# A change to a kernel

A Trainium2 kernel in Tile for eight cores. Each change is traced through the code before it is run; then its result is given, and at the end why.

## The inputs

From the reference program:

~~~python
kernel_name = 'mk_adj_preln_d4_adj_r2_d3ea9e'
~~~

The reference program's inputs, by name, type and shape, before any split over the cores:

~~~text
x: bfloat16 [8, 1024, 256]
adj: bfloat16 [8, 1024, 1024]
L0_gnn_Wq_w: bfloat16 [256, 256]
L0_gnn_Wq_b: bfloat16 [256]
L0_gnn_Wk_w: bfloat16 [256, 256]
L0_gnn_Wk_b: bfloat16 [256]
L0_gnn_Wv_w: bfloat16 [256, 256]
L0_gnn_Wv_b: bfloat16 [256]
L1_gnn_w: bfloat16 [256, 256]
L2_gnn_W: bfloat16 [256, 512]
L3_gnn_Wv: bfloat16 [256, 256]
L3_gnn_bv: bfloat16 [256]
L3_gnn_aw: bfloat16 [512, 1]
L3_gnn_ab: bfloat16 [1]
L3_gnn_Wk: bfloat16 [3, 256, 256]
L3_gnn_bk: bfloat16 [3, 256]
~~~

## The kernel

This version passes the check below. Lines that stand in the diff are not repeated here, as marked.

~~~python
from concourse import mybir
from concourse.masks import make_identity
from concourse.libnrt import (
    PhysicalAddress,
    get_dma_mask_from_physical,
    logical_to_physical_core_id,
)
BF = mybir.dt.bfloat16
F32 = mybir.dt.float32
ALU = mybir.AluOpType
ACT = mybir.ActivationFunctionType
P = 128
NC = 8
D = 256
LN_EPS = 1e-5
SHARD = ("core_a", "core_b", "hbm")
def input_shard_spec():
    return {"x": (SHARD, None, None), "adj": (SHARD, None, None)}
def kernel(tc, ins, outs):
    nc = tc.nc
    out = outs[0]
    x, adj = ins["x"], ins["adj"]
    with (
        tc.sbuf_pool(name="sb", bufs=1) as sb,
        tc.sbuf_pool(name="wk", bufs=3) as wk,
        tc.psum_pool(name="ps", bufs=1) as ps,
        nc.allow_low_precision("bf16 matmul operands"),
        nc.allow_non_contiguous_dma("bias columns"),
    ):
        def mmtile(name):
            return ps.tile([P, 512], F32, name=name, tag="mm", bufs=4)
        def mmtile_bf(name):
# ... lines 33 to 344 stand in the diff
                def phys(rank, arm=arm, r=r):
                    return logical_to_physical_core_id(arm.logical - r + rank, arm.node_id_4, trn_type="TRN2")
                root = phys(0)
                if r == 0:
                    cc.wait_entry_barrier(synchronizes=[l[:] for l in land])
                    inc = sum(bin(get_dma_mask_from_physical(phys(s), root)).count("1") for s in range(1, 8))
                    for c in range(NC):
                        nc.gpsimd.dma_start(out=out[0, c * P:(c + 1) * P, :], in_=outc[c][:])
                        cc.wait_inc(cc.sems[c], inc, acquire=[land[c][:]])
                        nc.gpsimd.dma_start(out=out[1:8, c * P:(c + 1) * P, :].rearrange("r p d -> p r d"), in_=land[c][:, 1:8, :])
                else:
                    pa = PhysicalAddress.from_phys(root, node_id=arm.node_id_4)
                    mask = get_dma_mask_from_physical(arm.pa.phys, root)
                    for c in range(NC):
                        cc.remote_dma(land[c][:, r, :], outc[c][:], remote_sem=cc.sems[c], pid=pa.pnc, routing_id=pa.rid, dma_engine_mask=mask)
~~~

## The check

Each version is built for the chip and then run in the instruction-level simulator with its race detector on. The run must end, and the outputs must be finite and agree with the reference within bounds. A version can fail by a data race, a semaphore race, a deadlock, NaN or inf, wrong values, a read of memory that it has not written, or a refusal by the build. The simulator fills memory that was never written with NaN and refuses most reads of bytes that still belong to an earlier tile. Tile gives a tile its slot at its first write; tiles of one tag take their slots in the order in which the code first writes them, while other ready work may be reordered; a deadlock over slots is found when the kernel is built.

## Change 1, to the kernel above

~~~diff
--- before.py
+++ after.py
@@ -33,312 +33,476 @@
             return ps.tile([P, 1024], BF, name=name, tag="mm", bufs=4)
         def acctile(name, w=512):
             return ps.tile([P, w], F32, name=name, tag="acc", bufs=4)
+        V, S, G, T, SY = nc.vector, nc.scalar, nc.gpsimd, nc.tensor, nc.sync
+        S.preload_act_table_set("natural_log_exp_and_others")
+        order = tc.manual_schedule()
+        order.__enter__()
         xin = sb.tile([P, NC, D], BF, name="xin")
         xr = x[0].rearrange("(c p) d -> p c d", p=P)
-        for g in range(2):
-            nc.sync.dma_start(out=xin[:, 4 * g:4 * g + 4, :], in_=xr[:, 4 * g:4 * g + 4, :])
         wq = sb.tile([P, 2, 257], BF, name="wq")
         wkk = sb.tile([P, 2, D], BF, name="wkk")
         bkc = sb.tile([P, 2], BF, name="bkc")
-        nc.scalar.dma_start(out=wq[:, :, 0:256], in_=ins["L0_gnn_Wq_w"][:].rearrange("(o p) d -> p o d", p=P))
-        nc.scalar.dma_start(out=wkk[:], in_=ins["L0_gnn_Wk_w"][:].rearrange("(o p) d -> p o d", p=P))
+        adjn = [sb.tile([P, 1024], BF, name=f"adjn{c}") for c in range(NC)]
+        wv = sb.tile([P, 2, D], BF, name="wv")
+        bvb = sb.tile([P, D], BF, name="bvb")
+        SY.dma_start(out=xin[:, 0:4, :], in_=xr[:, 0:4, :])
+        S.dma_start(out=wq[:, :, 0:256], in_=ins["L0_gnn_Wq_w"][:].rearrange("(o p) d -> p o d", p=P))
+        S.dma_start(out=wkk[:], in_=ins["L0_gnn_Wk_w"][:].rearrange("(o p) d -> p o d", p=P))
+        SY.dma_start(out=xin[:, 4:8, :], in_=xr[:, 4:8, :])
+        for c in range(4):
+            SY.dma_start(out=adjn[c][:], in_=adj[0, c * P:(c + 1) * P, :])
+        SY.dma_start(out=wv[:], in_=ins["L0_gnn_Wv_w"][:].rearrange("(o p) d -> p o d", p=P))
+        SY.dma_start(out=bvb[:], in_=ins["L0_gnn_Wv_b"][:].unsqueeze(0).to_broadcast([P, D]))
+        for c in range(4, NC):
+            SY.dma_start(out=adjn[c][:], in_=adj[0, c * P:(c + 1) * P, :])
         ident = sb.tile([P, P], BF, name="ident")
         make_identity(nc, ident[:])
-        nc.gpsimd.dma_start(out=wq[:, :, 256], in_=ins["L0_gnn_Wq_b"][:].rearrange("(o p) -> p o", p=P))
-        nc.gpsimd.dma_start(out=bkc[:], in_=ins["L0_gnn_Wk_b"][:].rearrange("(o p) -> p o", p=P))
-        adjn = [sb.tile([P, 1024], BF, name=f"adjn{c}") for c in range(NC)]
-        for c in range(NC):
-            nc.sync.dma_start(out=adjn[c][:], in_=adj[0, c * P:(c + 1) * P, :])
-        wv = sb.tile([P, 2, D], BF, name="wv")
-        nc.gpsimd.dma_start(out=wv[:], in_=ins["L0_gnn_Wv_w"][:].rearrange("(o p) d -> p o d", p=P))
-        bvb = sb.tile([P, D], BF, name="bvb")
-        nc.gpsimd.dma_start(out=bvb[:], in_=ins["L0_gnn_Wv_b"][:].unsqueeze(0).to_broadcast([P, D]))
+        G.dma_start(out=wq[:, :, 256], in_=ins["L0_gnn_Wq_b"][:].rearrange("(o p) -> p o", p=P))
+        G.dma_start(out=bkc[:], in_=ins["L0_gnn_Wk_b"][:].rearrange("(o p) -> p o", p=P))
         w1 = sb.tile([P, 2, D], BF, name="w1")
-        nc.gpsimd.dma_start(out=w1[:], in_=ins["L1_gnn_w"][:].rearrange("(f p) o -> p f o", p=P))
+        SY.dma_start(out=w1[:], in_=ins["L1_gnn_w"][:].rearrange("(f p) o -> p f o", p=P))
         w2 = sb.tile([P, 2, 512], BF, name="w2")
-        nc.gpsimd.dma_start(out=w2[:], in_=ins["L2_gnn_W"][:].rearrange("(o p) f -> p o f", p=P))
-        wv3 = sb.tile([P, 2, D], BF, name="wv3")
-        nc.gpsimd.dma_start(out=wv3[:], in_=ins["L3_gnn_Wv"][:].rearrange("(f p) o -> p f o", p=P))
-        awb = sb.tile([P, 512], BF, name="awb")
-        nc.gpsimd.dma_start(out=awb[:], in_=ins["L3_gnn_aw"][:, :].rearrange("a b -> b a").to_broadcast([P, 512]))
-        bv3b = sb.tile([P, D], BF, name="bv3b")
-        nc.gpsimd.dma_start(out=bv3b[:], in_=ins["L3_gnn_bv"][:].unsqueeze(0).to_broadcast([P, D]))
-        abb = sb.tile([P, 1], BF, name="abb")
-        nc.gpsimd.dma_start(out=abb[:], in_=ins["L3_gnn_ab"][:].unsqueeze(0).to_broadcast([P, 1]))
+        SY.dma_start(out=w2[:], in_=ins["L2_gnn_W"][:].rearrange("(o p) f -> p o f", p=P))
         wk3 = sb.tile([P, 3, 2, D], BF, name="wk3")
-        for k in range(3):
-            nc.gpsimd.dma_start(out=wk3[:, k], in_=ins["L3_gnn_Wk"][k].rearrange("(f p) o -> p f o", p=P))
-        bk3 = sb.tile([P, 3, D], BF, name="bk3")
-        for k in range(3):
-            nc.gpsimd.dma_start(out=bk3[:, k], in_=ins["L3_gnn_bk"][k:k + 1].to_broadcast([P, D]))
-        def ln_pair(xa, c0, h, tag):
+        SY.dma_start(out=wk3[:].rearrange("p k f o -> p (k f) o"), in_=ins["L3_gnn_Wk"][:].rearrange("k (f p) o -> p (k f) o", p=P))
+        epsc = sb.tile([P, 1], F32, name="epsc")
+        V.memset(epsc[:], LN_EPS)
+        ones = sb.tile([P, P], BF, name="ones")
+        V.memset(ones[:], 1.0)
+        vaug = sb.tile([P, NC, 257], BF, name="vaug")
+        V.memset(vaug[:, :, 256:257], 1.0)
+        g2 = sb.tile([P, NC, 257], BF, name="g2")
+        V.memset(g2[:, :, 256:257], 1.0)
+        def stats(xa, c0, tag):
             st = wk.tile([P, 2, 6], F32, name=f"st{tag}", tag="st")
             mv = wk.tile([P, 2, 2], F32, name=f"mv{tag}", tag="mv")
             for k in range(2):
-                nc.vector.bn_stats(out=st[:, k, :], in_=xa[:, c0 + k, :])
-                nc.vector.bn_aggr(out=mv[:, k, :], in_=st[:, k, :])
+                V.bn_stats(out=st[:, k, :], in_=xa[:, c0 + k, :])
+                V.bn_aggr(out=mv[:, k, :], in_=st[:, k, :])
             rstd = wk.tile([P, 2], F32, name=f"rstd{tag}", tag="rstd")
             lnv = wk.tile([P, 2], F32, name=f"lnv{tag}", tag="lnv")
-            nc.scalar.activation(out=lnv[:], in_=mv[:, :, 1], func=ACT.Ln, bias=epsc[:], scale=1.0)
-            nc.scalar.activation(out=rstd[:], in_=lnv[:], func=ACT.Exp, scale=-0.5)
+            S.activation(out=lnv[:], in_=mv[:, :, 1], func=ACT.Ln, bias=epsc[:], scale=1.0)
+            S.activation(out=rstd[:], in_=lnv[:], func=ACT.Exp, scale=-0.5)
+            return mv, rstd
+        def norm(xa, c0, h, tag):
+            mv, rstd = stats(xa, c0, tag)
             nmr = wk.tile([P, 2], F32, name=f"nmr{tag}", tag="nmr")
-            nc.vector.scalar_tensor_tensor(out=nmr[:], in0=mv[:, :, 0], scalar=-1.0, in1=rstd[:], op0=ALU.mult, op1=ALU.mult)
-            for k in range(2):
-                nc.scalar.activation(out=h[:, c0 + k, :], in_=xa[:, c0 + k, :], func=ACT.Relu, bias=nmr[:, k:k + 1], scale=rstd[:, k:k + 1])
-        epsc = sb.tile([P, 1], F32, name="epsc")
-        nc.vector.memset(epsc[:], LN_EPS)
+            G.scalar_tensor_tensor(out=nmr[:], in0=mv[:, :, 0], scalar=-1.0, in1=rstd[:], op0=ALU.mult, op1=ALU.mult)
+            for k in range(2):
+                S.activation(out=h[:, c0 + k, :], in_=xa[:, c0 + k, :], func=ACT.Relu, bias=nmr[:, k:k + 1], scale=rstd[:, k:k + 1])
         h0 = sb.tile([P, NC, D], BF, name="h0", tag="h", bufs=2)
-        for g in range(4):
-            ln_pair(xin, 2 * g, h0, f"a{g}")
-        def transpose_half(h, hT, half, ev):
-            pt = mmtile_bf(f"pt{half}")
+        h0T = sb.tile([P, 2, 1024], BF, name="h0T", tag="hT", bufs=2)
+        def norm0(c0):
+            mv, rstd = stats(xin, c0, f"a{c0}")
+            return lambda: [V.tensor_scalar(out=h0[:, c0 + k, :], in0=xin[:, c0 + k, :], scalar1=mv[:, k, 0:1], scalar2=rstd[:, k:k + 1], op0=ALU.subtract, op1=ALU.mult) for k in range(2)]
+        def tr(h, c0, n, name):
+            pt = mmtile_bf(name)
             for d in range(2):
+                for k in range(n):
+                    T.transpose(out=pt[:, (d * n + k) * P:(d * n + k + 1) * P], in_=h[:, c0 + k, d * P:(d + 1) * P], identity=ident[:])
+            return pt[:, 0:2 * n * P].rearrange("p (d n) -> p d n", d=2)
+        mt = sb.tile([P, 2, D], BF, name="mt")
+        qk = sb.tile([P, 2], BF, name="qk")
+        wvt = sb.tile([P, 2, D], BF, name="wvt")
+        kb = sb.tile([P, 2], F32, name="kb")
+        kpT = sb.tile([P, 2, 1024], BF, name="kpT")
+        tk = sb.tile([P, NC], F32, name="tk")
+        x0b = sb.tile([P, NC, D], F32, name="x0b", tag="xa")
+        x1 = sb.tile([P, NC, D], F32, name="x1", tag="xb")
+        h1 = sb.tile([P, NC, D], BF, name="h1", tag="h", bufs=2)
+        adjT = [[sb.tile([P, 2, 512], BF, name=f"adjT{half}_{q}") for q in range(4)] for half in range(2)]
+        def aT(mc, half):
+            return adjT[half][mc // 2][:, mc % 2, :]
+        def tr_adj(half, q, eng, acc=False):
+            pa = ps.tile([P, 1024], BF, name=f"pa{half}{q}", tag="acc", bufs=4) if acc else mmtile_bf(f"pa{half}{q}")
+            for m in range(2):
+                mc = 2 * q + m
                 for k in range(4):
-                    nc.tensor.transpose(out=pt[:, d * 512 + k * P:d * 512 + (k + 1) * P], in_=h[:, half * 4 + k, d * P:(d + 1) * P], identity=ident[:])
-            src = pt[:].rearrange("p (d n) -> p d n", d=2)
-            dst = hT[:, :, half * 512:(half + 1) * 512]
-            if ev == "v":
-                nc.vector.tensor_copy(out=dst, in_=src)
+                    T.transpose(out=pa[:, m * 512 + k * P:m * 512 + (k + 1) * P], in_=adjn[half * 4 + k][:, mc * P:(mc + 1) * P], identity=ident[:])
+            src = pa[:].rearrange("p (m n) -> p m n", m=2)
+            if eng == "v":
+                V.tensor_copy(out=adjT[half][q][:], in_=src)
             else:
-                nc.scalar.copy(out=dst, in_=src)
-        mt = sb.tile([P, 2, D], BF, name="mt")
-        wvt = sb.tile([P, 2, 257], BF, name="wvt")
-        kb = sb.tile([P, 2], F32, name="kb")
+                S.copy(out=adjT[half][q][:], in_=src)
+        def kprime(half, eng):
+            for i in range(2):
+                pkp = mmtile(f"pkp{half}{i}")
+                for d in range(2):
+                    T.matmul(pkp[:], lhsT=mt[:, d, i * P:(i + 1) * P], rhs=h0T[:, d, half * 512:(half + 1) * 512], start=(d == 0), stop=(d == 1))
+                dst = kpT[:, i, half * 512:(half + 1) * 512]
+                if eng[i] == "v":
+                    V.tensor_scalar(out=dst, in0=pkp[:], scalar1=kb[:, i:i + 1], scalar2=None, op0=ALU.add)
+                else:
+                    S.activation(out=dst, in_=pkp[:], func=ACT.Identity, bias=kb[:, i:i + 1], scale=1.0)
+        def keybias(half):
+            pq = mmtile(f"pq{half}")
+            for c in range(4):
+                for d in range(2):
+                    cc = half * 4 + c
+                    T.matmul(pq[:, c:c + 1], lhsT=h0T[:, d, cc * P:(cc + 1) * P], rhs=qk[:, d:d + 1], start=(d == 0), stop=(d == 1))
+            V.tensor_copy(out=tk[:, half * 4:half * 4 + 4], in_=pq[:, 0:4])
+        def values(pr, eng):
+            pv = mmtile(f"pv{pr}")
+            for k in range(2):
+                c = 2 * pr + k
+                for d in range(2):
+                    T.matmul(pv[:, k * 256:(k + 1) * 256], lhsT=h0T[:, d, c * P:(c + 1) * P], rhs=wvt[:, d, :], start=(d == 0), stop=(d == 1))
+            src = pv[:].rearrange("p (c d) -> p c d", c=2)
+            if eng == "v":
+                V.tensor_copy(out=vaug[:, 2 * pr:2 * pr + 2, 0:256], in_=src)
+            else:
+                S.copy(out=vaug[:, 2 * pr:2 * pr + 2, 0:256], in_=src)
+        wT = {}
+        po = {}
+        def score(half, k):
+            pst = mmtile(f"ps{half}{k}")
+            for d in range(2):
+                T.matmul(pst[:], lhsT=kpT[:, d, k * P:(k + 1) * P], rhs=h0T[:, d, half * 512:(half + 1) * 512], start=(d == 0), stop=(d == 1))
+            ex = wk.tile([P, 512], BF, name=f"ex{half}{k}", tag="ex")
+            S.activation(out=ex[:], in_=pst[:], func=ACT.Exp, bias=tk[:, k:k + 1], scale=1.0)
+            w = wk.tile([P, 512], BF, name=f"w{half}{k}", tag="w", bufs=6)
+            V.tensor_tensor(out=w[:], in0=ex[:], in1=aT(k, half), op=ALU.mult)
+            wT[half, k] = w
+        def pv_mm(half, i, k):
+            if (half, i) not in po:
+                po[half, i] = acctile(f"po{half}{i}", 257)
+            T.matmul(po[half, i][:], lhsT=wT[half, k][:, i * P:(i + 1) * P], rhs=vaug[:, k, :], start=(k == 0), stop=(k == NC - 1))
+        def pv(half, k):
+            for i in range(4):
+                pv_mm(half, i, k)
+        def epi0(half, i):
+            c = half * 4 + i
+            rs = wk.tile([P, 1], F32, name=f"rs{c}", tag="rs")
+            V.reciprocal(out=rs[:], in_=po[half, i][:, 256:257])
+            V.scalar_tensor_tensor(out=x1[:, c, :], in0=po[half, i][:, 0:256], scalar=rs[:], in1=x0b[:, c, :], op0=ALU.mult, op1=ALU.add)
+        n0, n2 = norm0(0), norm0(2)
         for i in range(2):
             pm = mmtile(f"pm{i}")
             for o in range(2):
-                nc.tensor.matmul(pm[:, 0:257], lhsT=wkk[:, o, i * P:(i + 1) * P], rhs=wq[:, o, :], start=(o == 0), stop=(o == 1))
-            nc.vector.tensor_copy(out=mt[:, i, :], in_=pm[:, 0:256])
-            nc.vector.tensor_copy(out=wvt[:, i, 256:257], in_=pm[:, 256:257])
+                T.matmul(pm[:, 0:257], lhsT=wkk[:, o, i * P:(i + 1) * P], rhs=wq[:, o, :], start=(o == 0), stop=(o == 1))
+            S.copy(out=mt[:, i, :], in_=pm[:, 0:256])
+            S.copy(out=qk[:, i:i + 1], in_=pm[:, 256:257])
         pk = mmtile("pk")
         for i in range(2):
             for o in range(2):
-                nc.tensor.matmul(pk[:, i:i + 1], lhsT=wq[:, o, i * P:(i + 1) * P], rhs=bkc[:, o:o + 1], start=(o == 0), stop=(o == 1))
-        nc.vector.tensor_copy(out=kb[:], in_=pk[:, 0:2])
-        h0T = sb.tile([P, 2, 1024], BF, name="h0T", tag="hT", bufs=2)
-        transpose_half(h0, h0T, 0, "v")
-        transpose_half(h0, h0T, 1, "v")
-        kpT = sb.tile([P, 2, 1024], BF, name="kpT")
-        for half in range(2):
-            for i in range(2):
-                pkp = mmtile(f"pkp{half}{i}")
-                for d in range(2):
-                    nc.tensor.matmul(pkp[:], lhsT=mt[:, d, i * P:(i + 1) * P], rhs=h0T[:, d, half * 512:(half + 1) * 512], start=(d == 0), stop=(d == 1))
-                nc.scalar.activation(out=kpT[:, i, half * 512:(half + 1) * 512], in_=pkp[:], func=ACT.Identity, bias=kb[:, i:i + 1], scale=1.0)
+                T.matmul(pk[:, i:i + 1], lhsT=wq[:, o, i * P:(i + 1) * P], rhs=bkc[:, o:o + 1], start=(o == 0), stop=(o == 1))
+        S.copy(out=kb[:], in_=pk[:, 0:2])
+        n0()
+        n2()
+        def h0_tr(half):
+            src = tr(h0, 4 * half, 4, f"pt{half}")
+            V.tensor_scalar(out=h0T[:, 0, half * 512:(half + 1) * 512], in0=src[:, 0, :], scalar1=0.0, scalar2=None, op0=ALU.max)
+            S.activation(out=h0T[:, 1, half * 512:(half + 1) * 512], in_=src[:, 1, :], func=ACT.Relu)
+        h0_tr(0)
+        kprime(0, "vs")
+        keybias(0)
         pvw = mmtile_bf("pvw")
         for o in range(2):
             for d in range(2):
-                nc.tensor.transpose(out=pvw[:, d * 256 + o * P:d * 256 + (o + 1) * P], in_=wv[:, o, d * P:(d + 1) * P], identity=ident[:])
-        nc.vector.tensor_copy(out=wvt[:, :, 0:256], in_=pvw[:, 0:512].rearrange("p (d o) -> p d o", d=2))
-        adjT = [[sb.tile([P, 2, 512], BF, name=f"adjT{half}_{q}") for q in range(4)] for half in range(2)]
-        def aT(mc, half):
-            return adjT[half][mc // 2][:, mc % 2, :]
-        def adj_transpose(half):
-            for q in range(4):
-                pa = mmtile_bf(f"pa{half}{q}")
-                for mm in range(2):
-                    mc = 2 * q + mm
-                    for k in range(4):
-                        nc.tensor.transpose(out=pa[:, mm * 512 + k * P:mm * 512 + (k + 1) * P], in_=adjn[half * 4 + k][:, mc * P:(mc + 1) * P], identity=ident[:])
-                if q % 2:
-                    nc.scalar.copy(out=adjT[half][q][:], in_=pa[:].rearrange("p (m n) -> p m n", m=2))
-                else:
-                    nc.vector.tensor_copy(out=adjT[half][q][:], in_=pa[:].rearrange("p (m n) -> p m n", m=2))
-        adj_transpose(0)
-        vaug = sb.tile([P, NC, 257], BF, name="vaug")
-        nc.vector.memset(vaug[:, :, 256:257], 1.0)
-        tk = sb.tile([P, NC], F32, name="tk")
+                T.transpose(out=pvw[:, d * 256 + o * P:d * 256 + (o + 1) * P], in_=wv[:, o, d * P:(d + 1) * P], identity=ident[:])
+        tr_adj(0, 0, "v", acc=True)
+        score(0, 0)
+        S.copy(out=wvt[:], in_=pvw[:, 0:512].rearrange("p (d o) -> p d o", d=2))
+        n4, n6 = norm0(4), norm0(6)
+        n4()
+        n6()
+        score(0, 1)
+        tr_adj(0, 1, "v", acc=True)
+        values(0, "s")
+        h0_tr(1)
+        score(0, 2)
         for c in range(NC):
-            pv = mmtile(f"pv{c}")
-            for d in range(2):
-                nc.tensor.matmul(pv[:, 0:257], lhsT=h0T[:, d, c * P:(c + 1) * P], rhs=wvt[:, d, :], start=(d == 0), stop=(d == 1))
-            nc.vector.tensor_copy(out=vaug[:, c, 0:256], in_=pv[:, 0:256])
-            nc.vector.tensor_copy(out=tk[:, c:c + 1], in_=pv[:, 256:257])
-        x0b = sb.tile([P, NC, D], F32, name="x0b", tag="xa")
-        for c in range(NC):
-            nc.gpsimd.tensor_tensor(out=x0b[:, c, :], in0=xin[:, c, :], in1=bvb[:], op=ALU.add)
-        deg = sb.tile([P, NC], F32, name="deg")
-        scr = sb.tile([P, 1024], BF, name="scr")
-        x1 = sb.tile([P, NC, D], F32, name="x1", tag="xb")
-        h1 = sb.tile([P, NC, D], BF, name="h1", tag="h", bufs=2)
-        adj_done = False
-        for half in range(2):
-            if half == 1:
-                adj_transpose(1)
-            po = [acctile(f"po{half}{i}", 257) for i in range(4)]
-            wT = []
-            for k in range(NC):
-                pst = mmtile(f"ps{half}{k}")
-                for d in range(2):
-                    nc.tensor.matmul(pst[:], lhsT=kpT[:, d, k * P:(k + 1) * P], rhs=h0T[:, d, half * 512:(half + 1) * 512], start=(d == 0), stop=(d == 1))
-                ex = wk.tile([P, 512], BF, name=f"ex{half}{k}", tag="ex")
-                nc.scalar.activation(out=ex[:], in_=pst[:], func=ACT.Exp, bias=tk[:, k:k + 1], scale=1.0)
-                w = wk.tile([P, 512], BF, name=f"w{half}{k}", tag="w", bufs=4)
-                nc.vector.tensor_tensor(out=w[:], in0=ex[:], in1=aT(k, half), op=ALU.mult)
-                wT.append(w)
-                for i in range(4):
-                    nc.tensor.matmul(po[i][:], lhsT=w[:, i * P:(i + 1) * P], rhs=vaug[:, k, :], start=(k == 0), stop=(k == NC - 1))
-            for i in range(4):
-                c = half * 4 + i
-                rs = wk.tile([P, 1], F32, name=f"rs{c}", tag="rs")
-                nc.vector.reciprocal(out=rs[:], in_=po[i][:, 256:257])
-                nc.vector.scalar_tensor_tensor(out=x1[:, c, :], in0=po[i][:, 0:256], scalar=rs[:], in1=x0b[:, c, :], op0=ALU.mult, op1=ALU.add)
-                if i % 2:
-                    ln_pair(x1, c - 1, h1, f"b{c}")
-        def agg_half_mm(acc, h, half, mcs):
+            G.tensor_tensor(out=x0b[:, c, :], in0=xin[:, c, :], in1=bvb[:], op=ALU.add)
+        kprime(1, "vs")
+        tr_adj(0, 2, "v", acc=True)
+        score(0, 3)
+        keybias(1)
+        values(1, "s")
+        tr_adj(0, 3, "v", acc=True)
+        pv(0, 0)
+        score(0, 4)
+        values(2, "v")
+        pv(0, 1)
+        score(0, 5)
+        pv(0, 2)
+        values(3, "v")
+        pv(0, 3)
+        score(0, 6)
+        pv(0, 4)
+        score(0, 7)
+        pv(0, 5)
+        tr_adj(1, 0, "v")
+        pv(0, 6)
+        score(1, 0)
+        pv(0, 7)
+        tr_adj(1, 1, "s")
+        score(1, 1)
+        epi0(0, 0)
+        epi0(0, 1)
+        score(1, 2)
+        epi0(0, 2)
+        epi0(0, 3)
+        pv(1, 0)
+        tr_adj(1, 2, "s")
+        score(1, 3)
+        pv(1, 1)
+        norm(x1, 0, h1, "b0")
+        score(1, 4)
+        pv(1, 2)
+        tr_adj(1, 3, "v")
+        score(1, 5)
+        pv(1, 3)
+        norm(x1, 2, h1, "b2")
+        score(1, 6)
+        pv(1, 4)
+        score(1, 7)
+        degb = sb.tile([P, 1024], F32, name="degb")
+        pdeg = {}
+        def deg_mm(half, mcs):
+            if half not in pdeg:
+                pdeg[half] = mmtile(f"pdeg{half}")
+            for mc in mcs:
+                T.matmul(pdeg[half][:], lhsT=ones[:], rhs=aT(mc, half), start=(mc == 0), stop=(mc == NC - 1))
+        def deg_ev(half):
+            sl = degb[:, half * 512:(half + 1) * 512]
+            V.tensor_scalar(out=sl, in0=pdeg[half][:], scalar1=1e-6, scalar2=None, op0=ALU.max)
+            V.reciprocal(out=sl, in_=sl)
+        deg_mm(0, range(0, 4))
+        for i in range(4):
+            for k in range(5, NC):
+                pv_mm(1, i, k)
+            if i < 2:
+                epi0(1, i)
+        norm(x1, 4, h1, "b4")
+        for i in range(2, 4):
+            epi0(1, i)
+        norm(x1, 6, h1, "b6")
+        def agg(acc, h, half, mcs):
             for mc in mcs:
                 for f in range(2):
-                    nc.tensor.matmul(acc[half][f][:], lhsT=h[:, mc, f * P:(f + 1) * P], rhs=aT(mc, half), start=(mc == 0), stop=(mc == NC - 1))
-        for c in range(NC):
-            nc.scalar.activation(out=scr[:], in_=adjn[c][:], func=ACT.Copy, accum_out=deg[:, c:c + 1])
+                    T.matmul(acc[half][f][:], lhsT=h[:, mc, f * P:(f + 1) * P], rhs=aT(mc, half), start=(mc == 0), stop=(mc == NC - 1))
         x2 = sb.tile([P, NC, D], F32, name="x2", tag="xa")
         h2 = sb.tile([P, NC, D], BF, name="h2", tag="h", bufs=2)
         acc = [[acctile(f"ag1{half}{f}") for f in range(2)] for half in range(2)]
-        agg_half_mm(acc, h1, 0, range(0, 4))
-        agg_half_mm(acc, h1, 1, range(0, 4))
-        agg_half_mm(acc, h1, 0, range(4, 8))
-        agg_half_mm(acc, h1, 1, range(4, 8))
-        for half in range(2):
+        ags = {}
+        def ev1(half):
             ag = wk.tile([P, 2, 512], BF, name=f"ag1s{half}", tag="ag", bufs=2)
-            nc.scalar.copy(out=ag[:, 0, :], in_=acc[half][0][:])
-            nc.vector.tensor_copy(out=ag[:, 1, :], in_=acc[half][1][:])
-            for pr in range(2):
-                pw = mmtile(f"pw1{half}{pr}")
-                for k in range(2):
-                    for f in range(2):
-                        nc.tensor.matmul(pw[:, k * 256:(k + 1) * 256], lhsT=ag[:, f, (2 * pr + k) * P:(2 * pr + k + 1) * P], rhs=w1[:, f, :], start=(f == 0), stop=(f == 1))
-                c0 = half * 4 + pr * 2
-                nc.vector.tensor_tensor(out=x2[:, c0:c0 + 2, :], in0=pw[:].rearrange("p (c d) -> p c d", c=2), in1=x1[:, c0:c0 + 2, :], op=ALU.add)
-                ln_pair(x2, c0, h2, f"c{c0}")
-        rdeg = sb.tile([P, NC], F32, name="rdeg")
-        nc.vector.tensor_scalar(out=rdeg[:], in0=deg[:], scalar1=1e-6, scalar2=None, op0=ALU.max)
-        nc.vector.reciprocal(out=rdeg[:], in_=rdeg[:])
-        ones = sb.tile([P, P], BF, name="ones")
-        nc.vector.memset(ones[:], 1.0)
-        rdb = sb.tile([P, 1024], F32, name="rdb")
-        for half in range(2):
-            prd = mmtile(f"prd{half}")
-            for k in range(4):
-                dg = wk.tile([P, P], BF, name=f"dg{half}{k}", tag="dg")
-                c = half * 4 + k
-                nc.vector.tensor_scalar(out=dg[:], in0=ident[:], scalar1=rdeg[:, c:c + 1], scalar2=None, op0=ALU.mult)
-                nc.tensor.matmul(prd[:, k * P:(k + 1) * P], lhsT=ones[:], rhs=dg[:], start=True, stop=True)
-            nc.vector.tensor_copy(out=rdb[:, half * 512:(half + 1) * 512], in_=prd[:])
+            S.copy(out=ag[:, 0, :], in_=acc[half][0][:])
+            V.tensor_copy(out=ag[:, 1, :], in_=acc[half][1][:])
+            ags[half] = ag
+        def out1(half, pr):
+            ag = ags[half]
+            pw = mmtile(f"pw1{half}{pr}")
+            for k in range(2):
+                for f in range(2):
+                    T.matmul(pw[:, k * 256:(k + 1) * 256], lhsT=ag[:, f, (2 * pr + k) * P:(2 * pr + k + 1) * P], rhs=w1[:, f, :], start=(f == 0), stop=(f == 1))
+            c0 = half * 4 + pr * 2
+            V.tensor_tensor(out=x2[:, c0:c0 + 2, :], in0=pw[:].rearrange("p (c d) -> p c d", c=2), in1=x1[:, c0:c0 + 2, :], op=ALU.add)
+            norm(x2, c0, h2, f"c{c0}")
+        agg(acc, h1, 0, range(0, 4))
+        deg_mm(0, range(4, 8))
+        deg_ev(0)
+        agg(acc, h1, 1, range(0, 4))
+        u = sb.tile([P, 2, 2], F32, name="u")
+        uscr = sb.tile([P, D], F32, name="uscr")
+        ub = sb.tile([P, 2], F32, name="ub")
+        ubs = sb.tile([P, 3], F32, name="ubs")
+        usm = sb.tile([P, 2, 4], BF, name="usm")
+        u2b = sb.tile([P, 2, P], BF, name="u2b")
+        bks = sb.tile([P, D], F32, name="bks")
+        wv3 = sb.tile([P, 2, D], BF, name="wv3")
+        awb = sb.tile([P, 512], BF, name="awb")
+        bv3b = sb.tile([P, D], BF, name="bv3b")
+        abb = sb.tile([P, 1], BF, name="abb")
+        bk3 = sb.tile([P, 3, D], BF, name="bk3")
+        G.dma_start(out=wv3[:], in_=ins["L3_gnn_Wv"][:].rearrange("(f p) o -> p f o", p=P))
+        G.dma_start(out=awb[:], in_=ins["L3_gnn_aw"][:, :].rearrange("a b -> b a").to_broadcast([P, 512]))
+        G.dma_start(out=bv3b[:], in_=ins["L3_gnn_bv"][:].unsqueeze(0).to_broadcast([P, D]))
+        G.dma_start(out=abb[:], in_=ins["L3_gnn_ab"][:].unsqueeze(0).to_broadcast([P, 1]))
+        for k in range(3):
+            G.dma_start(out=bk3[:, k], in_=ins["L3_gnn_bk"][k:k + 1].to_broadcast([P, D]))
+        G.tensor_tensor(out=bks[:], in0=bk3[:, 0, :], in1=bk3[:, 1, :], op=ALU.add)
+        G.tensor_tensor(out=bks[:], in0=bks[:], in1=bk3[:, 2, :], op=ALU.add)
+        def uprod():
+            for f in range(2):
+                for a in range(2):
+                    V.scalar_tensor_tensor(out=uscr[:], in0=wv3[:, f, :], scalar=1.0, in1=awb[:, a * 256:(a + 1) * 256], op0=ALU.mult, op1=ALU.mult, accum_out=u[:, f, a:a + 1])
+            for a in range(2):
+                V.scalar_tensor_tensor(out=uscr[:], in0=bv3b[:], scalar=1.0, in1=awb[:, a * 256:(a + 1) * 256], op0=ALU.mult, op1=ALU.mult, accum_out=ub[:, a:a + 1])
+            V.tensor_tensor(out=ub[:, 1:2], in0=ub[:, 1:2], in1=abb[:], op=ALU.add)
+            V.tensor_scalar(out=ubs[:, 0:1], in0=ub[:, 0:1], scalar1=0.2, scalar2=None, op0=ALU.mult)
+            V.tensor_scalar(out=ubs[:, 1:2], in0=ub[:, 1:2], scalar1=0.8, scalar2=None, op0=ALU.mult)
+            V.tensor_scalar(out=ubs[:, 2:3], in0=ub[:, 1:2], scalar1=-0.2, scalar2=-27.631021, op0=ALU.mult, op1=ALU.add)
+            for f in range(2):
+                V.tensor_copy(out=usm[:, f, 0:2], in_=u[:, f, :])
+                V.tensor_tensor(out=usm[:, f, 2:4], in0=u[:, f, :], in1=usm[:, f, 0:2], op=ALU.subtract)
+                V.tensor_scalar(out=u2b[:, f, :], in0=ones[:], scalar1=u[:, f, 1:2], scalar2=None, op0=ALU.mult)
+        uprod()
+        agg(acc, h1, 0, range(4, 8))
+        ev1(0)
+        agg(acc, h1, 1, range(4, 6))
+        out1(0, 0)
+        out1(0, 1)
+        agg(acc, h1, 1, range(6, 8))
+        ev1(1)
+        deg_mm(1, range(0, 8))
+        out1(1, 0)
+        deg_ev(1)
+        out1(1, 1)
         w2t = sb.tile([P, 4, D], BF, name="w2t")
         pw2 = mmtile_bf("pw2")
         for f in range(4):
             for o in range(2):
-                nc.tensor.transpose(out=pw2[:, f * 256 + o * P:f * 256 + (o + 1) * P], in_=w2[:, o, f * P:(f + 1) * P], identity=ident[:])
-        nc.vector.tensor_copy(out=w2t[:], in_=pw2[:].rearrange("p (f o) -> p f o", f=4))
+                T.transpose(out=pw2[:, f * 256 + o * P:f * 256 + (o + 1) * P], in_=w2[:, o, f * P:(f + 1) * P], identity=ident[:])
+        S.copy(out=w2t[:], in_=pw2[:].rearrange("p (f o) -> p f o", f=4))
         x3 = sb.tile([P, NC, D], F32, name="x3", tag="xb")
         h3 = sb.tile([P, NC, D], BF, name="h3", tag="h", bufs=2)
         h2T = sb.tile([P, 2, 1024], BF, name="h2T", tag="hT", bufs=2)
         acc = [[acctile(f"ag2{half}{f}") for f in range(2)] for half in range(2)]
-        agg_half_mm(acc, h2, 0, range(0, 4))
-        agg_half_mm(acc, h2, 1, range(0, 4))
-        transpose_half(h2, h2T, 0, "s")
-        agg_half_mm(acc, h2, 0, range(4, 8))
-        agg_half_mm(acc, h2, 1, range(4, 8))
-        transpose_half(h2, h2T, 1, "s")
-        for half in range(2):
+        pw = {}
+        def ev2(half):
             ag = wk.tile([P, 2, 512], BF, name=f"ag2s{half}", tag="ag", bufs=2)
             for f in range(2):
-                nc.vector.tensor_tensor(out=ag[:, f, :], in0=acc[half][f][:], in1=rdb[:, half * 512:(half + 1) * 512], op=ALU.mult)
-            for pr in range(2):
-                pw = mmtile(f"pw2{half}{pr}")
-                for k in range(2):
-                    cc = half * 4 + pr * 2 + k
-                    sl = pw[:, k * 256:(k + 1) * 256]
-                    for f in range(2):
-                        nc.tensor.matmul(sl, lhsT=h2T[:, f, cc * P:(cc + 1) * P], rhs=w2t[:, f, :], start=(f == 0), stop=False)
-                    for f in range(2):
-                        nc.tensor.matmul(sl, lhsT=ag[:, f, (2 * pr + k) * P:(2 * pr + k + 1) * P], rhs=w2t[:, 2 + f, :], start=False, stop=(f == 1))
-                c0 = half * 4 + pr * 2
-                nc.vector.scalar_tensor_tensor(out=x3[:, c0:c0 + 2, :], in0=pw[:].rearrange("p (c d) -> p c d", c=2), scalar=0.0, in1=x2[:, c0:c0 + 2, :], op0=ALU.max, op1=ALU.add)
-                ln_pair(x3, c0, h3, f"d{c0}")
-        u = sb.tile([P, 2, 2], F32, name="u")
-        uscr = sb.tile([P, D], F32, name="uscr")
-        for f in range(2):
-            for a in range(2):
-                nc.vector.scalar_tensor_tensor(out=uscr[:], in0=wv3[:, f, :], scalar=1.0, in1=awb[:, a * 256:(a + 1) * 256], op0=ALU.mult, op1=ALU.mult, accum_out=u[:, f, a:a + 1])
-        ub = sb.tile([P, 2], F32, name="ub")
-        for a in range(2):
-            nc.vector.scalar_tensor_tensor(out=uscr[:], in0=bv3b[:], scalar=1.0, in1=awb[:, a * 256:(a + 1) * 256], op0=ALU.mult, op1=ALU.mult, accum_out=ub[:, a:a + 1])
-        nc.vector.tensor_tensor(out=ub[:, 1:2], in0=ub[:, 1:2], in1=abb[:], op=ALU.add)
-        ubs = sb.tile([P, 3], F32, name="ubs")
-        nc.vector.tensor_scalar(out=ubs[:, 0:1], in0=ub[:, 0:1], scalar1=0.2, scalar2=None, op0=ALU.mult)
-        nc.vector.tensor_scalar(out=ubs[:, 1:2], in0=ub[:, 1:2], scalar1=0.8, scalar2=None, op0=ALU.mult)
-        nc.vector.tensor_scalar(out=ubs[:, 2:3], in0=ub[:, 1:2], scalar1=-0.2, scalar2=-27.631021, op0=ALU.mult, op1=ALU.add)
-        usm = sb.tile([P, 2, 4], BF, name="usm")
-        u2b = sb.tile([P, 2, P], BF, name="u2b")
-        for f in range(2):
-            nc.vector.tensor_copy(out=usm[:, f, 0:2], in_=u[:, f, :])
-            nc.vector.tensor_tensor(out=usm[:, f, 2:4], in0=u[:, f, :], in1=usm[:, f, 0:2], op=ALU.subtract)
-            nc.vector.tensor_scalar(out=u2b[:, f, :], in0=ones[:], scalar1=u[:, f, 1:2], scalar2=None, op0=ALU.mult)
-        bks = sb.tile([P, D], F32, name="bks")
-        nc.gpsimd.tensor_tensor(out=bks[:], in0=bk3[:, 0, :], in1=bk3[:, 1, :], op=ALU.add)
-        nc.gpsimd.tensor_tensor(out=bks[:], in0=bks[:], in1=bk3[:, 2, :], op=ALU.add)
+                V.tensor_tensor(out=ag[:, f, :], in0=acc[half][f][:], in1=degb[:, half * 512:(half + 1) * 512], op=ALU.mult)
+            ags[half] = ag
+        def self2(p):
+            pw[p] = mmtile(f"pw2{p}")
+            for k in range(2):
+                cc = 2 * p + k
+                for f in range(2):
+                    T.matmul(pw[p][:, k * 256:(k + 1) * 256], lhsT=h2T[:, f, cc * P:(cc + 1) * P], rhs=w2t[:, f, :], start=(k == 0 and f == 0), stop=False, skip_group_check=True)
+        def out2(p):
+            for k in range(2):
+                i = 2 * (p % 2) + k
+                for f in range(2):
+                    T.matmul(pw[p][:, k * 256:(k + 1) * 256], lhsT=ags[p // 2][:, f, i * P:(i + 1) * P], rhs=w2t[:, 2 + f, :], start=False, stop=(f == 1), skip_group_check=True)
+            c0 = 2 * p
+            V.scalar_tensor_tensor(out=x3[:, c0:c0 + 2, :], in0=pw[p][:].rearrange("p (c d) -> p c d", c=2), scalar=0.0, in1=x2[:, c0:c0 + 2, :], op0=ALU.max, op1=ALU.add)
+            norm(x3, c0, h3, f"d{c0}")
+        def h2_tr(half):
+            src = tr(h2, 4 * half, 4, f"ph2{half}")
+            S.copy(out=h2T[:, :, half * 512:(half + 1) * 512], in_=src)
+        for p in range(2):
+            agg(acc, h2, 0, range(2 * p, 2 * p + 2))
+            agg(acc, h2, 1, range(2 * p, 2 * p + 2))
+        h2_tr(0)
+        agg(acc, h2, 0, range(4, 8))
+        ev2(0)
+        agg(acc, h2, 1, range(4, 6))
+        h2_tr(1)
+        self2(0)
+        self2(1)
+        agg(acc, h2, 1, range(6, 8))
+        ev2(1)
+        out2(0)
+        out2(1)
+        self2(2)
+        self2(3)
+        out2(2)
+        out2(3)
         h3T = sb.tile([P, 2, 1024], BF, name="h3T", tag="hT", bufs=2)
         gB = sb.tile([P, 1024], BF, name="gB")
-        psc = ps.tile([P, NC, 4], F32, name="psc", tag="mm", bufs=4)
-        for half in range(2):
-            transpose_half(h3, h3T, half, "v")
-            pg = mmtile(f"pg{half}")
-            for f in range(2):
-                nc.tensor.matmul(pg[:], lhsT=u2b[:, f, :], rhs=h3T[:, f, half * 512:(half + 1) * 512], start=(f == 0), stop=(f == 1))
-            nc.scalar.activation(out=gB[:, half * 512:(half + 1) * 512], in_=pg[:], func=ACT.Exp, bias=ubs[:, 1:2], scale=0.8)
-        for c in range(NC):
-            for f in range(2):
-                nc.tensor.matmul(psc[:, c, :], lhsT=h3T[:, f, c * P:(c + 1) * P], rhs=usm[:, f, :], start=(f == 0), stop=(f == 1))
         scs = sb.tile([P, NC, 2], F32, name="scs")
         sct = sb.tile([P, NC, 4], F32, name="sct")
-        nc.vector.tensor_copy(out=sct[:], in_=psc[:])
-        nc.vector.tensor_tensor(out=scs[:], in0=sct[:, :, 0:2], in1=sct[:, :, 2:4], op=ALU.add)
         e1 = sb.tile([P, NC], F32, name="e1")
         e2 = sb.tile([P, NC], F32, name="e2")
         epi = sb.tile([P, NC], F32, name="epi")
-        nc.scalar.activation(out=e1[:], in_=scs[:, :, 0], func=ACT.Exp, bias=ub[:, 0:1], scale=1.0)
-        nc.scalar.activation(out=e2[:], in_=scs[:, :, 0], func=ACT.Exp, bias=ubs[:, 0:1], scale=0.2)
-        nc.scalar.activation(out=epi[:], in_=scs[:, :, 1], func=ACT.Exp, bias=ubs[:, 2:3], scale=-0.2)
-        alT = [[sb.tile([P, 512], BF, name=f"al{half}_{j}") for j in range(NC)] for half in range(2)]
-        for half in range(2):
-            for j in range(NC):
-                t = wk.tile([P, 512], BF, name=f"t{half}{j}", tag="ex")
-                nc.vector.tensor_scalar(out=t[:], in0=gB[:, half * 512:(half + 1) * 512], scalar1=e1[:, j:j + 1], scalar2=e2[:, j:j + 1], op0=ALU.mult, op1=ALU.max)
-                nc.vector.tensor_tensor(out=alT[half][j][:], in0=t[:], in1=aT(j, half), op=ALU.mult)
-        g2 = sb.tile([P, NC, 257], BF, name="g2")
-        nc.vector.memset(g2[:, :, 256:257], 1.0)
         z1 = sb.tile([P, NC, D], F32, name="z1", tag="xa")
-        for c in range(NC):
-            pz = mmtile(f"pz{c}")
-            for k in range(2):
-                for f in range(2):
-                    nc.tensor.matmul(pz[:, k * 256:(k + 1) * 256], lhsT=h3T[:, f, c * P:(c + 1) * P], rhs=wk3[:, 2 - k, f, :], start=(f == 0), stop=(f == 1))
-            nc.scalar.copy(out=g2[:, c, 0:256], in_=pz[:, 0:256])
-            nc.scalar.copy(out=z1[:, c, :], in_=pz[:, 256:512])
         rsx = sb.tile([P, NC], F32, name="rsx")
         y = sb.tile([P, NC, D], BF, name="y")
-        for c in range(NC):
-            pt1 = acctile(f"pt1{c}", 257)
-            for j in range(NC):
-                nc.tensor.matmul(pt1[:], lhsT=alT[c // 4][j][:, (c % 4) * P:(c % 4 + 1) * P], rhs=g2[:, j, :], start=(j == 0), stop=(j == NC - 1))
-            nc.vector.tensor_tensor(out=rsx[:, c:c + 1], in0=pt1[:, 256:257], in1=epi[:, c:c + 1], op=ALU.add)
-            nc.vector.reciprocal(out=rsx[:, c:c + 1], in_=rsx[:, c:c + 1])
-            nc.vector.scalar_tensor_tensor(out=y[:, c, :], in0=pt1[:, 0:256], scalar=rsx[:, c:c + 1], in1=z1[:, c, :], op0=ALU.mult, op1=ALU.add)
+        alT = [[sb.tile([P, 512], BF, name=f"al{half}_{j}") for j in range(NC)] for half in range(2)]
+        def h3_tr(p):
+            src = tr(h3, 2 * p, 2, f"ph3{p}")
+            V.tensor_copy(out=h3T[:, :, p * 256:(p + 1) * 256], in_=src)
+        def rowfac(half):
+            pg = mmtile(f"pg{half}")
+            for f in range(2):
+                T.matmul(pg[:], lhsT=u2b[:, f, :], rhs=h3T[:, f, half * 512:(half + 1) * 512], start=(f == 0), stop=(f == 1))
+            S.activation(out=gB[:, half * 512:(half + 1) * 512], in_=pg[:], func=ACT.Exp, bias=ubs[:, 1:2], scale=0.8)
+        def colfac(half):
+            psc = ps.tile([P, 4, 4], F32, name=f"psc{half}", tag="mm", bufs=4)
+            sl = slice(half * 4, half * 4 + 4)
+            for c in range(4):
+                for f in range(2):
+                    cc = half * 4 + c
+                    T.matmul(psc[:, c, :], lhsT=h3T[:, f, cc * P:(cc + 1) * P], rhs=usm[:, f, :], start=(f == 0), stop=(f == 1))
+            V.tensor_copy(out=sct[:, sl, :], in_=psc[:])
+            V.tensor_tensor(out=scs[:, sl, :], in0=sct[:, sl, 0:2], in1=sct[:, sl, 2:4], op=ALU.add)
+            S.activation(out=e1[:, sl], in_=scs[:, sl, 0], func=ACT.Exp, bias=ub[:, 0:1], scale=1.0)
+            S.activation(out=e2[:, sl], in_=scs[:, sl, 0], func=ACT.Exp, bias=ubs[:, 0:1], scale=0.2)
+            S.activation(out=epi[:, sl], in_=scs[:, sl, 1], func=ACT.Exp, bias=ubs[:, 2:3], scale=-0.2)
+        def alpha(half, j):
+            t = wk.tile([P, 512], BF, name=f"t{half}{j}", tag="ex")
+            V.tensor_scalar(out=t[:], in0=gB[:, half * 512:(half + 1) * 512], scalar1=e1[:, j:j + 1], scalar2=e2[:, j:j + 1], op0=ALU.mult, op1=ALU.max)
+            V.tensor_tensor(out=alT[half][j][:], in0=t[:], in1=aT(j, half), op=ALU.mult)
+        def zprod(c):
+            pz = mmtile(f"pz{c}")
+            for k in range(2):
+                for f in range(2):
+                    T.matmul(pz[:, k * 256:(k + 1) * 256], lhsT=h3T[:, f, c * P:(c + 1) * P], rhs=wk3[:, 2 - k, f, :], start=(f == 0), stop=(f == 1))
+            S.copy(out=g2[:, c, 0:256], in_=pz[:, 0:256])
+            S.copy(out=z1[:, c, :], in_=pz[:, 256:512])
+        pt1 = {}
+        def hop1(c, js):
+            if c not in pt1:
+                pt1[c] = acctile(f"pt1{c}", 257)
+            for j in js:
+                T.matmul(pt1[c][:], lhsT=alT[c // 4][j][:, (c % 4) * P:(c % 4 + 1) * P], rhs=g2[:, j, :], start=(j == 0), stop=(j == NC - 1))
+        def yrow(c):
+            V.tensor_tensor(out=rsx[:, c:c + 1], in0=pt1[c][:, 256:257], in1=epi[:, c:c + 1], op=ALU.add)
+            V.reciprocal(out=rsx[:, c:c + 1], in_=rsx[:, c:c + 1])
+            V.scalar_tensor_tensor(out=y[:, c, :], in0=pt1[c][:, 0:256], scalar=rsx[:, c:c + 1], in1=z1[:, c, :], op0=ALU.mult, op1=ALU.add)
+        h3_tr(0)
+        h3_tr(1)
+        colfac(0)
+        rowfac(0)
+        zprod(0)
+        zprod(1)
+        for j in range(4):
+            alpha(0, j)
+        zprod(2)
+        h3_tr(2)
+        zprod(3)
+        h3_tr(3)
+        colfac(1)
+        rowfac(1)
+        for j in range(4, 8):
+            alpha(0, j)
+        for j in range(4):
+            zprod(4 + j)
+            for c in range(4):
+                hop1(c, [j])
+        for j in range(4, 8):
+            for c in range(4):
+                hop1(c, [j])
+        for j in range(8):
+            alpha(1, j)
+            if j >= 4:
+                yrow(j - 4)
+        for c in range(4, 8):
+            hop1(c, range(8))
+            yrow(c)
         outc = [sb.tile([P, D], BF, name=f"outc{c}") for c in range(NC)]
         land = [sb.tile([P, 8, D], BF, name=f"land{c}") for c in range(NC)]
-        for c in range(NC):
+        z0 = {}
+        def zlast(c):
             pz = mmtile(f"pzz{c}")
             for f in range(2):
-                nc.tensor.matmul(pz[:, 0:256], lhsT=h3T[:, f, c * P:(c + 1) * P], rhs=wk3[:, 0, f, :], start=(f == 0), stop=(f == 1))
-            z0 = wk.tile([P, D], F32, name=f"z0{c}", tag="z0")
-            nc.vector.tensor_tensor(out=z0[:], in0=pz[:, 0:256], in1=bks[:], op=ALU.add)
+                T.matmul(pz[:, 0:256], lhsT=h3T[:, f, c * P:(c + 1) * P], rhs=wk3[:, 0, f, :], start=(f == 0), stop=(f == 1))
+            z0[c] = wk.tile([P, D], F32, name=f"z0{c}", tag="z0")
+            V.tensor_tensor(out=z0[c][:], in0=pz[:, 0:256], in1=bks[:], op=ALU.add)
+        zlast(0)
+        zlast(1)
+        for c in range(NC):
             pt2 = acctile(f"pt2{c}", 256)
             for j in range(NC):
-                nc.tensor.matmul(pt2[:], lhsT=alT[c // 4][j][:, (c % 4) * P:(c % 4 + 1) * P], rhs=y[:, j, :], start=(j == 0), stop=(j == NC - 1))
+                T.matmul(pt2[:], lhsT=alT[c // 4][j][:, (c % 4) * P:(c % 4 + 1) * P], rhs=y[:, j, :], start=(j == 0), stop=(j == NC - 1))
+            if c + 2 < NC:
+                zlast(c + 2)
             hh = wk.tile([P, D], F32, name=f"hh{c}", tag="hh")
-            nc.vector.scalar_tensor_tensor(out=hh[:], in0=pt2[:], scalar=rsx[:, c:c + 1], in1=z0[:], op0=ALU.mult, op1=ALU.add)
-            nc.vector.scalar_tensor_tensor(out=outc[c][:], in0=hh[:], scalar=0.0, in1=x3[:, c, :], op0=ALU.max, op1=ALU.add)
+            V.scalar_tensor_tensor(out=hh[:], in0=pt2[:], scalar=rsx[:, c:c + 1], in1=z0[c][:], op0=ALU.mult, op1=ALU.add)
+            V.scalar_tensor_tensor(out=outc[c][:], in0=hh[:], scalar=0.0, in1=x3[:, c, :], op0=ALU.max, op1=ALU.add)
+        order.__exit__(None, None, None)
         with tc.collective(replica_groups=[list(range(8))], shared_outs=[l[:] for l in land], sems=NC) as cc:
             for arm in tc.SwitchCoreId([mybir.EngineType.Pool]):
                 r = arm.logical % 8
~~~

### Trace

1. The hunk in order.
   - Short engine names, `S.preload_act_table_set(...)`, and `order = tc.manual_schedule()` entered by hand and closed before the collective.
   - Loads move from the Pool queue to the SP queue; `wk3` becomes one DMA.
   - `ones`, `vaug[...,256]`, `g2[...,256]` are set early.
   - `ln_pair` splits into `stats`/`norm`/`norm0`; `nmr` moves to Pool; the ReLU of `h0` moves to the PSUM evacuation.
   - `wvt` loses column 256, which becomes `qk`; `tk` comes from `keybias`.
   - Adjacency transposes of half 0 use tag `acc`; tag `w` goes from 4 to 6 buffers; attention is software-pipelined.
   - Degrees come from `ones` matmuls into `pdeg`, then `degb`.
   - `self2`/`out2` split one accumulation with `skip_group_check=True`.
   - `zprod`, `hop1`, `yrow`, `zlast` reorder the last layer.

2. Under a fixed order, a slot deadlock needs a tile's first write to precede, in code, or to share one instruction with, an access of the tile `bufs` places earlier. Tag `acc` (4 banks): pa00..pa03, each copied out inside `tr_adj`; then po00..po03 at `pv(0, 0)`, after the last copy. `po10` is first written at `pv(1, 0)`, below `epi0(0, 3)`, which reads the last of the old four. ag1 follows `epi0(1, 3)`; ag2 follows `ev1(1)`; pt10..pt13 follow `ev2(1)`. pt14 needs pt10, read by `yrow(0)` at j=4 of the alpha loop, earlier in code. pt20 needs pt14, read by `yrow(4)`. The ring always advances.

3. Tag `mm` (4 banks). Could a long-lived tile block it? `pvw` is written, then ps00, then `S.copy(out=wvt[:]...)` reads it: one tile in between. `pdeg0` opens before the last `pv_mm` and closes at `deg_ev(0)`; only `acc` tiles are written between. `pdeg1` has pw110 between it and `deg_ev(1)`. In layer 2 the order is ph20, ph21, pw20, pw21, then `out2(0)`, `out2(1)`, then pw22, pw23; pw22 takes ph20's bank, read long before. Eight banks in all, each tile at most 2 KiB.

4. Tag `w`, 6 slots. Number the tiles 8*half+k. Tile 6, `score(0, 6)`, needs tile 0, whose last reader is `pv(0, 0)`, earlier. Tile 10, `score(1, 2)`, needs tile 4: `pv(0, 4)` is earlier. Tile 15, `score(1, 7)`, needs tile 9: `pv(1, 1)` is earlier. Tiles 13..15 remain for `range(5, NC)`. `ex` has 3 slots and each is read by the next Vector line.

5. `norm0` keeps `mv` and `rstd` for a later lambda, with 3 slots. a0 and a2 are live, then `n0()`, `n2()`; a4 is the third and a6 reuses a0's slot, already read. The lambda binds per call, so the right `c0` is used. `z0` has 3 slots: at c=1, `zlast(3)` needs z00's slot, and its reader ran in trip 0; live are 1, 2, 3. Trip 5 makes z07 with 5, 6, 7 live.

6. One-slot and two-slot tags. `xa`: x0b is last read in `epi0(1, 3)`, x2 first written in `out1(0, 0)`; x2 last read in `out2(3)`, z1 first written in `zprod(0)`. `xb`: x1 last read in `out1(1, 1)`, x3 first written in `out2(0)`. `h`: h2 needs h0 (read last in `h0_tr(1)`), h3 needs h1 (last aggregation before `ev1(1)`). `hT`: h3T needs h0T, last read in `score(1, 7)`.

7. Is anything read before its writer in code? `score(0, 0)` needs kpT chunk 0, `tk[:,0]` and adjT[0][0]: `kprime(0)`, `keybias(0)`, `tr_adj(0, 0)` precede it. `score(0, 4)` needs the second half of keys, `keybias(1)` and q=2: all precede. `score(1, 2)` needs `tr_adj(1, 1)`, `score(1, 4)` needs `tr_adj(1, 2)`, `score(1, 6)` needs `tr_adj(1, 3)`: each is above. `pv(0, 4)` needs `values(2)`, `pv(0, 6)` needs `values(3)`: present. `values(0)` follows the `wvt` copy. `alpha(0, 4)` follows `colfac(1)`; `hop1(c, [7])` follows `zprod(7)`; `alpha(1, 0)` follows `rowfac(1)`. No read lacks its writer.

8. `self2` sets `start=(k == 0 and f == 0)`; columns 256..511 begin with start false. Do they add onto stale data? The Trainium skill's page on PSUM says the first matmul's flag clears the written bits of the whole 2 KiB bank on the quadrants written, and a later matmul onto clear bits overwrites. All 128 partitions are written, so k=1, f=0 overwrites and f=1 adds. `out2` then adds to both halves with no start; no start falls in that bank between, since pw21 owns another bank. The sum is right, and is read after all eight matmuls.

9. Other groups in one bank: `pq`, `psc`, `pv`, `pw1`, `pz` finish one column range before the next start, so cleared bits lose no data. `po`, `pdeg` and `pt1` each own a bank, so interleaving across them is harmless.

10. Two engines on one bank: `h0_tr` has Vector read `src[:, 0, :]` and Scalar `src[:, 1, :]` of the same pt bank. The skill's PSUM page makes a simultaneous read a collision. Both accesses are to one tile, whose same-bank accesses by two engines are serialized by the framework; the fixed order does not remove semaphores in any printed line.

11. Values. ReLU after the transpose equals ReLU before, elementwise, and `h0` has no other reader. `qk[:, d]` replaces the old column 256 with the same rounding. `ones`ᵀ·aT sums adj[n, m] over m, placing deg[n] on every partition; the maximum and reciprocal follow in fp32, where the old reciprocal passed through a bf16 diagonal. `wk3` groups (k f) with strides 65536 and 32768, f count 2, so the group is uniform, and the tile side matches.

12. Legality. `G.scalar_tensor_tensor` has only SBUF operands (`mv`, `rstd`, `nmr`), so the PSUM ban is not touched; the skill does not say whether Pool takes this very form. Vector two-input operations start at partition 0. Transposes write bf16 into bf16 tiles with even runs. Scalar pairs `mv`/`rstd` and `e1`/`e2` are both fp32.

13. Space: `w` adds 2048 bytes per partition; `scr` (2048), `dg` (768) and `rdeg` go; `degb` replaces `rdb`. No growth.

14. Names: `acc` is rebound after both `ev1` calls, so `ev1` sees ag1 and `ev2` sees ag2; `ags` entries are overwritten after `out1(1, 1)`. The `ag` tag's two slots are free by then.

15. Forecast: no fault was found. The riskiest new access is the unstarted half of `pw[p]`, closed by `start=(k == 0 and f == 0)` clearing the whole bank first. The remaining doubt is a builder refusal of the Pool instruction or of the new schedule calls. A pass is expected.

Verdict before the run: it passes the check (chance of passing: 81 in 100).

### Result

The version was refused by the build.

~~~text
ValueError: I-559: Engine Pool is invalid for TensorScalarPtr instruction. Must be DVE. A scalar_tensor_tensor runs only on the Vector engine (DVE), and the compiler refuses the program. Use nc.vector.scalar_tensor_tensor
~~~

## Trying a fix

The build refuses a TensorScalarPtr instruction on Engine Pool and says it must be DVE, the Vector engine. The only such instruction issued through `G` is the `nmr` line of `norm`, `G.scalar_tensor_tensor(out=nmr[:], ...)`. The change set it off: `ln_pair` issued the same operation on `nc.vector`. Step 12 of the trace cleared the operands' memory but left open whether Pool takes this form, and step 15 kept that doubt. A repair can supply `nmr` as minus mean times `rstd` from an engine that takes the instruction. Vector does so in one instruction, with the arithmetic unchanged; Pool would need another form and an intermediate value. Every other printed `scalar_tensor_tensor` is already issued through `V`, and the other computations printed on `G` are `tensor_tensor` additions, a form the passing kernel already ran there.

~~~diff
--- before.py
+++ after.py
@@ -88,5 +88,5 @@
             mv, rstd = stats(xa, c0, tag)
             nmr = wk.tile([P, 2], F32, name=f"nmr{tag}", tag="nmr")
-            G.scalar_tensor_tensor(out=nmr[:], in0=mv[:, :, 0], scalar=-1.0, in1=rstd[:], op0=ALU.mult, op1=ALU.mult)
+            V.scalar_tensor_tensor(out=nmr[:], in0=mv[:, :, 0], scalar=-1.0, in1=rstd[:], op0=ALU.mult, op1=ALU.mult)
             for k in range(2):
                 S.activation(out=h[:, c0 + k, :], in_=xa[:, c0 + k, :], func=ACT.Relu, bias=nmr[:, k:k + 1], scale=rstd[:, k:k + 1])
~~~

The refused instruction goes back to the engine that the message names, with the same operands and tiles, so no space or slot count changes. In `norm` its inputs come from earlier Vector and Scalar lines and its readers follow, so the fixed order gains no cycle. What remains is what the early refusal may have hidden: the calls of `manual_schedule`, `skip_group_check=True`, and the unstarted half of `pw[p]`. The trace's slot order holds, so a pass is likely. Chance of passing: 85 in 100.

The patched version passed the check.

The run confirms that the one refused instruction was the fault and that it hid no second one; the patched version was not run on a chip. The patch cures the fault for the check: `norm` now issues `nmr` on Vector, with the same arithmetic. It gives up one part of the change, the move of `nmr` to Pool. No other printed place needs mending, and the reordered code stays as the change wrote it.

## Why change 1 failed

The rule that decides the case is that this instruction runs on one engine alone, and it comes from the build's message. Before the change, the engine name in `ln_pair` protected the line. `norm` is called for `h1`, `h2` and `h3`, and the refusal depends on no schedule, shape or value.

On a chip. The build refuses this version, so no program exists and nothing reaches a chip.

The trace in hindsight. Step 12 stopped short: it reached the right line, saw rightly that its operands lie in SBUF, and left open whether Pool takes the instruction. Step 15 went wrong: it kept that doubt but reported no fault and forecast a pass. Legal memory does not show a legal engine. The diff itself gave the warning: the removed line said `nc.vector.scalar_tensor_tensor`, the other elementwise work on Pool is `G.tensor_tensor`, and no printed line of the passing kernel runs the fused form there. That made it the riskiest new line, not the `pw[p]` half that step 15 named.

The slot counts of steps 4 and 5 hold: a0, a2 and a4 fill three slots, and a6 reuses the slot of a0. Step 11 is right that the old reciprocal passed through a bf16 diagonal, since `dg` was `BF`. The patched version passed with the remaining reordered code unchanged.

To carry over. When a change moves an instruction to another engine, check that this engine takes the instruction itself, apart from where its operands lie; Pool does not take a fused `scalar_tensor_tensor`, while the passing kernel already ran `tensor_tensor` additions there.
